# A change to a kernel

A Trainium2 kernel in raw Bass. Each change is traced through the code before it is run; then its result is given, and at the end why.

## The inputs

The reference program's inputs, by name, type and shape:

~~~text
L0_attn_hidden_states: float32 [1, 1024, 256]
L0_attn_ln1_w: float32 [256]
L0_attn_W_in: float32 [256, 770]
L0_attn_conv_w: float32 [4, 512]
L0_attn_conv_b: float32 [512]
L0_attn_dt_bias: float32 [2]
L0_attn_A_log: float32 [2]
L0_attn_D: float32 [2]
L0_attn_norm_w: float32 [256]
L0_attn_W_out: float32 [256, 256]
L0_attn_ln2_w: float32 [256]
L0_attn_w1: float32 [256, 1024]
L0_attn_w3: float32 [256, 1024]
L0_attn_w2: float32 [1024, 256]
L0_ffn_factors: float32 [8, 256, 256]
L0_ffn_bias: float32 [256]
L1_attn_W_Q: float32 [32, 256, 64]
L1_attn_W_K: float32 [8, 256, 64]
L1_attn_W_V: float32 [8, 256, 64]
L1_attn_W_O: float32 [8, 64, 256]
L1_ffn_gate_w: float32 [8, 256]
L1_ffn_w1: float32 [8, 704, 256]
L1_ffn_w3: float32 [8, 704, 256]
L1_ffn_w2: float32 [8, 256, 704]
~~~

## The kernel

This version passes the check below. Parts that the changes do not touch are left out, as marked.

~~~python
from contextlib import ExitStack
import numpy as np
import concourse.bass as bass
from concourse import mybir
F32 = mybir.dt.float32
F32R = mybir.dt.float32r
BF16 = mybir.dt.bfloat16
I32 = mybir.dt.int32
U32 = mybir.dt.uint32
ALU = mybir.AluOpType
ACT = mybir.ActivationFunctionType
AX_X = mybir.AxisListType.X
P = 128
T = 1024
TT = T // P
D = 256
# ... lines 17 to 21 left out
H_SSD = 2
# ... lines 23 to 30 left out
QH = 32 // HEADS
QKV = HEADS * DH
QB = QKV // P
E = 8
I = 704
IH = I // 2
IB = (I + P - 1) // P
ILAST = I - (IB - 1) * P
TOP = 2
TILES_MAX = TOP * T // P + E - 1
SLOT_TILES = E * TT + 1
SLOT_W = D + 4
MASK = -1.0e30
C_LN1, C_NORM, C_LN2, C_CONVW, C_CONVB, C_DTB, C_ALOG, C_D = 0, 2, 4, 6, 22, 26, 28, 30
N_SMALL = 32
C_IDENT, C_LE, C_GT, C_LT, C_ONES, C_NEGS, C_NEGA, C_IOTA = 0, 128, 256, 384, 512, 640, 768, 896
C_TOKEN = C_IOTA + 24
N_CONST = C_TOKEN + TT + 1
def build(nc, x_in, small_in, const_in, w_in, w_out, f_w13, f_w2, factors, ffn_bias, wq, wk, wv, wo,
          gate, m_w1, m_w3, m_w2, m_w2t, out):
    slots_in = nc.dram_tensor("expert_in", [SLOT_TILES * P, SLOT_W], F32, kind="Internal").ap()
    with ExitStack() as ctx:
        def sb(name, cols, dt=F32):
            return ctx.enter_context(nc.sbuf_tensor(name, [P, cols], dt))
        def sem(name):
            return ctx.enter_context(nc.semaphore(name))
        def view(tensor, start, *dims):
            n = int(np.prod(dims))
            a = tensor[:, start:start + n]
            if len(dims) == 2:
                return a.rearrange("p (a b) -> p a b", a=dims[0])
            if len(dims) == 3:
                return a.rearrange("p (a b c) -> p a b c", a=dims[0], b=dims[1])
            return a
        def overlay(name, below, cols):
            with ExitStack() as scope:
                if below:
                    scope.enter_context(nc.sbuf_tensor(name + "_below", [P, below], F32))
                return scope.enter_context(nc.sbuf_tensor(name, [P, cols], F32R))
        K_AT = 2 * E * KD * I - QB * T
        k_hi = view(overlay("k_hi", K_AT, QB * T), 0, QB, T)
        FAC_AT = -(-KD * N_IN // 8) * 8
        WQ_AT = FAC_AT + RANK * KD * D
        qkv_w = [view(overlay(name, below, 3 * KD * QKV), 0, 3, KD * QKV)
                 for name, below in (("qkv_w_hi", WQ_AT + KD * QKV), ("qkv_w_lo", FAC_AT + KD * D))]
        hT_lo = view(overlay("hT_lo", WQ_AT + QH * KD * QKV + KD * T, KD * T), 0, KD, T)
        A_AT = WQ_AT + QH * KD * QKV + 2 * KD * T
        ffn_a = [view(overlay(name, A_AT + i * FB * GW, FB * GW), 0, FB, GW) for i, name in enumerate(("ffn_a_hi", "ffn_a_lo"))]
        early = sb("early", 2 * E * KD * I)
# ... lines 80 to 85 stand in the diff
        fac_sb = view(early, at, RANK, KD * D); at += RANK * KD * D
        wq_sb = view(early, at, QH, KD * QKV); at += QH * KD * QKV
        zs = view(early, at, KD, T); kv_at = at; at += KD * T
        yg = view(early, at, KD, T); at += KD * T
        xpad = view(early, at, CONV_BLOCKS, T + TAPS - 1)
        at += CONV_BLOCKS * (T + TAPS - 1)
        cv = view(early, at, CONV_BLOCKS, T)
        at += CONV_BLOCKS * T
        assert at <= 2 * E * KD * I
        mixed_w = view(early, FAC_AT, KD, D)
        ffn_act = [early[:, i * GW:(i + 1) * GW] for i in range(2)]
        qkv_src = [early[:, c:c + KD * QKV] for c in (WQ_AT, kv_at, kv_at + KD * QKV)]
        ew1 = view(early, 0, E, KD * I)
        ew3 = view(early, E * KD * I, E, KD * I)
        at = 0
        fw13 = mid[:, at:at + 2 * KD * FF].rearrange("p (w k n) -> p w k n", w=2, k=KD); at += 2 * KD * FF
        fw2 = view(mid, at, FB, D); at += FB * D
# ... lines 103 to 109 stand in the diff
        sq = view(mid, at, 2, H_SSD * P); at += 4 * P
        state = view(mid, at, 2, H_SSD, P); at += 2 * H_SSD * P
        assert at <= E * IB * D
        qT = view(mid, 0, QB, T)
        v_sb = view(mid, 2 * QB * T, TT, QKV)
        ew2 = view(mid, 0, E, IB * D)
        q_hi, q_lo = (view(overlay(name, 5120 + i * QB * P, QB * P), 0, QB, P) for i, name in enumerate(("q_hi", "q_lo")))
        fw13_split = (view(overlay("ffn_w_hi", 2 * GW, 2 * KD * FF), 0, 2 * KD, FF), fw13_lo)
        fw2_split = (view(overlay("ffn_w2_hi", 2 * GW + 2 * KD * FF, FB * D), 0, FB, D), fw2_lo)
        work = sb("work", 7 * 1024)
        wo_sb = view(work, 6144, QB, D)
        sgate = [view(work, 0, GW), view(work, GW, GW)]
        at = 0
        xs = view(work, at, 2, SLOT_W); at += 2 * SLOT_W
        eg = view(work, at, 2, IH); at += I
        ea = view(work, at, 2, I); at += 2 * I
# ... lines 126 to 131 stand in the diff
        small = sb("small", N_SMALL)
        bias_sb = sb("bias_sb", D)
        gate_t = sb("gate_sb", KD * E); gate_sb = view(gate_t, 0, KD, E)
        ident_b = sb("ident_b", P, BF16)
        neg_s = sb("neg_s", H_SSD * P, BF16)
        neg_a = sb("neg_a", P, BF16)
        stats_t = sb("stats", TT * 6); stats = view(stats_t, 0, TT, 6)
        mv_t = sb("mv", TT * 2); mv = view(mv_t, 0, TT, 2)
        veps = sb("veps", TT); rstd = sb("rstd", TT)
        veps2 = sb("veps2", TT); rstd2 = sb("rstd2", TT)
# ... lines 142 to 147 stand in the diff
        dec_t = sb("dec", 2 * TT * H_SSD)
        dec = view(dec_t, 0, 2, TT, H_SSD)
        nmax = sb("nmax", TT * HEADS)
        psums = sb("psums", TT * HEADS)
        pinv = sb("pinv", TT * HEADS)
        rt_t = sb("rt", 8 * TT * E)
        prob_e, top_v, chosen = (view(rt_t, i * TT * E, TT, E) for i in range(3))
        onehot = view(rt_t, 3 * TT * E, TT, TOP, E)
        slot_e = view(rt_t, 5 * TT * E, TT, TOP, E)
        rank_e = view(rt_t, 7 * TT * E, TT, E)
        base_e = view(dts_t, 0, TT + 1, E)
        rs_t = sb("rs", 12 * TT)
        rs = [rs_t[:, i * TT:(i + 1) * TT] for i in range(12)]
        top_f = view(rs_t, 8 * TT, TT, TOP)
        slot_f = view(rs_t, 10 * TT, TT, TOP)
        top_i_t = sb("top_i", TT * 8, U32); top_i = view(top_i_t, 0, TT, 8)
        slot_i_t = sb("slot_i", TOP * TT, U32); slot_i = view(slot_i_t, 0, TT, TOP)
        ecmp = view(bias_sb, 0, 24, E)
        eid_f = bias_sb[:, 216:240]
        eid = sb("eid", 24, I32)
        region = sb("region", 24, I32)
        dest = top_i_t[:, 0:24]
        w_first, w_second = bias_sb[:, 0:24], bias_sb[:, 24:48]
        dest_now = slot_i_t[:, 0:2]
        w_now = rs_t[:, 0:2]
        hT_hi = view(overlay("hT_hi", 2 * TT * D, KD * T), 0, KD, T)
        hT_split = (hT_hi, hT_lo)
        with nc.sbuf_tensor("rows", [P, 2 * TT * D + KD * T + TT * SLOT_W], F32) as rows_t:
            x = view(rows_t, 0, TT, D)
            xn_t = rows_t[:, TT * D:2 * TT * D]
            xn = view(xn_t, 0, TT, D)
            hT_t = rows_t[:, 2 * TT * D:2 * TT * D + KD * T]
            hT = view(hT_t, 0, KD, T)
            slot_rows = view(rows_t, 2 * TT * D + KD * T, TT, SLOT_W); hh = slot_rows[:, :, 0:D]
        zT = view(hT_t, 1024, QB, P)
        routed_T = view(hT_t, 1536, 2, KD * P)
        probs = [work[:, b * 1024:(b + 1) * 1024] for b in range(3)] + [hT_t[:, 0:1024]]
        pT = [work[:, 3072:4096], work[:, 4096:5120], xn_t[:, 0:1024], xn_t[:, 1024:2048]]
        split_t = sb("split", 4 * KD * I, F32R)
        split_w = [[view(split_t, (w * 2 + part) * KD * I, KD, I) for part in range(2)] for w in range(2)]
        xsT_t = sb("xsT", 4 * D, F32R)
        xsT = [[view(xsT_t, (2 * part + b) * D, KD, P) for b in range(2)] for part in range(2)]
        ps = ctx.enter_context(nc.psum_tensor("ps", [P, 8, 512], F32))
        s_x = [sem(f"x_loaded{g}") for g in range(GROUPS)]
        s_ident = sem("identity_loaded")
        s_small, s_const, s_win, s_mixw, s_ffnw = (sem(n) for n in (
            "small_loaded", "const_loaded", "win_loaded", "wout_loaded", "ffnw_loaded"))
        s_fac, s_wq, s_kv, s_wo, s_gate = (sem(n) for n in (
            "factors_loaded", "wq_loaded", "kv_loaded", "wo_loaded", "gate_loaded"))
# ... lines 197 to 204 left out
        s_dtp, s_dtv, s_dta = sem("dt_proj"), sem("dt_vector"), sem("dt_scalar")
        s_decp, s_dec, s_dd = sem("decay_sum"), sem("decay_exp"), sem("decay_dt")
        s_ramp, s_front_tr, s_front_seg, s_front_g = (sem(n) for n in (
            "ramp", "chunk_transposed", "segments", "bc_product"))
# ... lines 209 to 266 left out
        def score_row(u):
            at = score_banks(u)
            return ps[:, at:at + 2, :].rearrange("p a b -> p (a b)")[:, 0:(u // HEADS + 1) * P]
# ... lines 270 to 276 left out
        def mixing_bank(t):
            at = (t % 2) * D
            return ps[:, 2 + t // 2 if t < GT else (t - GT) // 2, at:at + D]
# ... lines 280 to 283 left out
        def _(sp):
# ... lines 285 to 296 left out
            for e in range(E):
                sp.dma_start(slots_in[e * T:(e + 1) * T, :].rearrange("(t p) w -> p t w", p=P),
                             pad[:, :].unsqueeze(1).broadcast_to([P, TT, SLOT_W])).then_inc(s_padded, 16)
# ... lines 300 to 321 left out
            below_v = 2 * QB * T // (IB * D)
            for e in range(below_v):
                sp.dma_start(ew2[:, e, 0:(IB - 1) * D], m_w2[:, e]).then_inc(s_e2, 16)
            sp.wait_ge(s_pv, TT * HEADS // 2)
            for e in range(below_v, E):
                sp.dma_start(ew2[:, e, 0:(IB - 1) * D], m_w2[:, e]).then_inc(s_e2, 16)
            sp.dma_start(mid[0:ILAST, :].rearrange("p (e r) -> p e r", e=E)[:, :, (IB - 1) * D:],
# ... lines 329 to 334 left out
            sp.wait_ge(s_table, 1)
            sp.wait_ge(s_scat, TOP * TT * 16)
            for b in range(2):
                load_slots(b, b)
            with sp.Fori(0, LAST // 2 - 1) as j:
                for b in range(2):
                    sp.wait_ge(s_ext, 2 * j + b + 1)
                    sp.wait_ge(s_dest, 2 * j + b + 1)
                    load_slots(2 * j + b + 2, b)
            sp.wait_ge(s_ext, LAST - 1)
            sp.wait_ge(s_dest, LAST - 1)
            load_slots(LAST, 0)
            sp.wait_ge(s_eys, 16 * TILES_MAX)
        @block.gpsimd
        def _(pool):
            n_pool = [0]
            def link(ins):
                n_pool[0] += 1
                ins.then_inc(s_pool, 1)
                pool.wait_ge(s_pool, n_pool[0])
            nc.gpsimd.memset(mhalf[:, :], -0.5).then_inc(s_pool0, 1)
            nc.gpsimd.memset(xpad[:, :, 0:TAPS - 1], 0.0).then_inc(s_pool0, 1)
            pool.wait_ge(s_pool0, 2)
            nc.gpsimd.memset(pad[:, 0:D], 0.0)
            nc.gpsimd.memset(pad[:, D + 1:D + 2], -1.0)
            nc.gpsimd.memset(pad[:, D + 2:], 0.0)
            def by_head(a):
                return a.rearrange("p (h l) -> p h l", h=H_SSD)
            def along(a):
                return a.unsqueeze(2).broadcast_to([P, H_SSD, P])
            def rstds(ph, g):
                pool.wait_ge(s_var, norms_to(ph, g))
                c = slice(g * GT, (g + 1) * GT)
                nc.gpsimd.tensor_tensor(rstd[:, c], veps[:, c], mhalf[:, c], ALU.pow).then_inc(s_rstd, 1)
                if ph == PH_MIX:
                    pool.wait_ge(s_var2, g + 1)
                    nc.gpsimd.tensor_tensor(rstd2[:, c], veps2[:, c], mhalf[:, c],
                                            ALU.pow).then_inc(s_rstd2, 1)
            for g in range(GROUPS):
                rstds(PH_MIX, g)
            pool.wait_ge(s_const, 16)
            nc.gpsimd.tensor_copy(pad[:, D:D + 1], cst[:, C_TOKEN + TT:C_TOKEN + TT + 1]).then_inc(s_pad, 1)
            pool.wait_ge(s_fac, 16)
            for r in range(1, RANK):
                link(nc.gpsimd.tensor_tensor(fac_sb[:, 0], fac_sb[:, 0], fac_sb[:, r], ALU.add))
            nc.gpsimd.tensor_scalar(fac_sb[:, 0], fac_sb[:, 0], float(1.0 / np.sqrt(RANK)), None,
                                    ALU.mult).then_inc(s_fsum, 1)
            for c in range(TT):
                b = c % 2
                if c == 0:
# ... lines 385 to 392 stand in the diff
                if c >= 2:
                    pool.wait_ge(s_y, c - 1)
                    pool.wait_ge(s_st, c - 1)
                if c < TT - 1:
                    nc.gpsimd.tensor_tensor(by_head(ddx[:, b]), tok[:, b, 0:P].unsqueeze(1).broadcast_to([P, H_SSD, P]),
                                            along(dts[2][:, c, :]), ALU.mult).then_inc(s_ddx, 1)
                if c > 0:
                    pool.wait_ge(s_exp, c + 1)
                    nc.gpsimd.tensor_tensor(by_head(ce[:, b]), cv[:, 2:4, c * P:(c + 1) * P],
                                            by_head(decays[:, b, 2 * P:]), ALU.mult).then_inc(s_ce, 1)
            pool.wait_ge(s_yv, 1)
            nc.gpsimd.tensor_tensor(rstd2[:, :], veps2[:, :], mhalf[:, :], ALU.pow).then_inc(s_yr, 1)
            rstds(PH_FFN, 0)
            rstds(PH_FFN, 1)
            pool.wait_ge(s_f2hi, 1)
            for f in range(FB):
                nc.gpsimd.tensor_tensor(fw2_split[1][:, f], fw2[:, f], fw2_split[0][:, f].bitcast(F32),
                                        ALU.subtract).then_inc(s_f2lo, 1)
            for t in range(TT):
                pool.wait_ge(s_r2, t + 1)
                nc.gpsimd.tensor_tensor(x[:, t, :], x[:, t, :], xn[:, t, :], ALU.add).then_inc(s_xr, 1)
            pool.wait_ge(s_wq, 16)
            for r in range(1, QH):
                for a in range(4):
                    c = slice(a * KD * QKV // 4, (a + 1) * KD * QKV // 4)
                    ins = nc.gpsimd.tensor_tensor(wq_sb[:, 0, c], wq_sb[:, 0, c], wq_sb[:, r, c], ALU.add)
                if r < QH - 1:
                    link(ins)
            ins.then_inc(s_wqsum, 1)
            pool.wait_ge(s_gate, 32)
            for g in range(GROUPS):
                rstds(PH_FAC, g)
                for t in range(g * GT, (g + 1) * GT):
                    pool.wait_ge(s_hh, GT * (norms_to(PH_FAC, g) - 1) + t % GT + 1)
                    nc.gpsimd.tensor_tensor(x[:, t, :], x[:, t, :], bias_sb[:, :], ALU.add).then_inc(s_xb, 1)
                rstds(PH_ATT, g)
            def split_queries(m):
                i, pair = divmod(m, PAIRS)
                if m >= PAIRS:
                    pool.wait_ge(s_sc, 2 * (m - PAIRS) + 2)
                q = qT[:, pair, i * P:(i + 1) * P]
                nc.gpsimd.tensor_copy(q_hi[:, pair, :], q).then_inc(s_qhi, 1)
                pool.wait_ge(s_qhi, m + 1)
                nc.gpsimd.tensor_tensor(q_lo[:, pair, :], q, q_hi[:, pair, :].bitcast(F32),
                                        ALU.subtract).then_inc(s_qs, 1)
            pool.wait_ge(s_padded, (E + 1) * 16)
            pool.wait_ge(s_rstd, GROUPS * PH_MOE)
            pool.wait_ge(s_qa, scalar_fills(QB - 1))
            pool.wait_ge(s_qd, vector_fills(QB - 1))
# ... lines 442 to 482 left out
        def _(act):
            n_act = [0]
            def link(ins):
                n_act[0] += 1
                ins.then_inc(s_act, 1)
                act.wait_ge(s_act, n_act[0])
# ... lines 489 to 527 left out
            act.wait_ge(s_dtv, 1)
            nc.scalar.activation(dts[3], dts[3], ACT.Exp).then_inc(s_dta, 1)
            nc.scalar.activation(ea_log[:, :], small[:, C_ALOG:C_ALOG + H_SSD], ACT.Exp).then_inc(s_dta, 1)
            for q in range(CONV_BLOCKS, 2 * CONV_BLOCKS):
                projected(q)
            act.wait_ge(s_dtv, 2)
            nc.scalar.activation(dts[5], dts[4], ACT.Ln).then_inc(s_dta, 1)
# ... lines 535 to 538 left out
            nc.scalar.activation(dec_t[:, :], ps[:, 6, 0:2 * TT * H_SSD], ACT.Exp).then_inc(s_dec, 1)
            def squares(c):
# ... lines 541 to 543 left out
                nc.scalar.activation(sq[:, c % 2].rearrange("p (h l) -> p h l", h=H_SSD),
                                     yg[:, :, c * P:(c + 1) * P], ACT.Square).then_inc(s_sq, 1)
            def chunk(c):
# ... lines 547 to 551 left out
                act.wait_ge(s_front_seg, c + 1)
# ... lines 553 to 659 left out
            def weights_hi(e, w):
                nc.scalar.copy(split_w[w][0].rearrange("p k n -> p (k n)").unsqueeze(1),
# ... lines 662 to 706 left out
        def _(dve):
            n_dve = [0]
            def link(ins):
                n_dve[0] += 1
                ins.then_inc(s_dve, 1)
                dve.wait_ge(s_dve, n_dve[0])
            V = nc.vector
            def variances(ph, src, g, given=0):
                for t in range(g * GT + given, (g + 1) * GT):
                    if ph == PH_FFN:
                        dve.wait_ge(s_r2, t + 1)
                    elif ph == PH_FAC:
                        dve.wait_ge(s_x1, t + 1)
                    elif ph == PH_ATT:
                        dve.wait_ge(s_x2, t + 1)
                    ins = V.bn_stats(stats[:, t, :], src[:, t, :])
                link(ins)
                for t in range(g * GT, (g + 1) * GT):
                    ins = V.bn_aggr(mv[:, t, :], stats[:, t, :])
                link(ins)
                c = slice(g * GT, (g + 1) * GT)
                if ph == PH_FFN:
                    link(V.tensor_tensor(veps2[:, c], mv[:, c, 0], mv[:, c, 0], ALU.mult))
                    V.scalar_tensor_tensor(veps[:, c], mv[:, c, 1], EPS, veps2[:, c], ALU.add,
                                           ALU.add).then_inc(s_var, 1)
                else:
                    V.tensor_scalar(veps[:, c], mv[:, c, 1], EPS, None, ALU.add).then_inc(s_var, 1)
            def normalise(ph, src, g):
                dve.wait_ge(s_rstd, norms_to(ph, g))
                for t in range(g * GT, (g + 1) * GT):
                    if ph > 0:
                        dve.wait_ge(s_tr, norms_to(ph - 1, g))
                    if ph == PH_FFN:
                        V.tensor_scalar(hh[:, t, :], src[:, t, :], rstd[:, t:t + 1], None,
                                        ALU.mult).then_inc(s_hh, 1)
                    else:
                        V.tensor_scalar(hh[:, t, :], src[:, t, :], mv[:, t, 0:1], rstd[:, t:t + 1],
                                        ALU.subtract, ALU.mult).then_inc(s_hh, 1)
            for g in range(GROUPS):
                dve.wait_ge(s_x[g], 16)
                variances(PH_MIX, x, g)
            for g in range(GROUPS):
                c = slice(g * GT, (g + 1) * GT)
                dve.wait_ge(s_rstd, g + 1)
                link(V.tensor_tensor(veps2[:, c], rstd[:, c], rstd[:, c], ALU.mult))
                link(V.tensor_tensor(veps2[:, c], veps2[:, c], mv[:, c, 1], ALU.mult))
                V.tensor_scalar(veps2[:, c], veps2[:, c], EPS, None, ALU.add).then_inc(s_var2, 1)
                dve.wait_ge(s_rstd2, g + 1)
                link(V.tensor_tensor(rstd2[:, c], rstd2[:, c], rstd[:, c], ALU.mult))
                for t in range(g * GT, (g + 1) * GT):
                    V.tensor_scalar(hh[:, t, :], x[:, t, :], mv[:, t, 0:1], rstd2[:, t:t + 1],
                                    ALU.subtract, ALU.mult).then_inc(s_hh, 1)
            for t in range(TT):
                V.tensor_scalar(xn[:, t, :], x[:, t, :], mv[:, t, 0:1], rstd[:, t:t + 1],
                                ALU.subtract, ALU.mult)
            dve.wait_ge(s_const, 16)
            V.tensor_copy(ident_b[:, :], ident)
            for h in range(H_SSD):
                V.tensor_copy(neg_s[:, h * P:(h + 1) * P], cst[:, C_NEGS:C_NEGS + P])
            V.tensor_copy(neg_a[:, :], cst[:, C_NEGA:C_NEGA + P]).then_inc(s_cbf, 1)
            dve.wait_ge(s_small, 16)
            dve.wait_ge(s_mixw, 16)
            for k in range(KD):
                V.tensor_scalar(wout_sb[:, k, :], wout_sb[:, k, :], small[:, C_NORM + k:C_NORM + k + 1], None,
                                ALU.mult).then_inc(s_wn, 1)
            def row(c):
                return small[:, c:c + H_SSD].unsqueeze(1).broadcast_to([P, TT, H_SSD])
            dve.wait_ge(s_dtp, 1)
            link(V.tensor_tensor(dts[6], ps[:, 6, 64:64 + TT * H_SSD].rearrange("p (t h) -> p t h", h=H_SSD),
                                 row(C_DTB), ALU.add))
            V.scalar_tensor_tensor(dts_t[:, 48:64], dts_t[:, 96:112], -1.0, dts_t[:, 96:112], ALU.mult,
                                   ALU.min).then_inc(s_dtv, 1)
            def convolve(g):
                dve.wait_ge(s_evac, (g + 1) * CONV_BLOCKS)
                for k in range(TAPS - 1):
                    for c in range(CONV_BLOCKS):
                        if k:
                            dve.wait_ge(s_conv, (g * (TAPS - 1) + k - 1) * CONV_BLOCKS + c + 1)
                        a = cv[:, c, g * GW:(g + 1) * GW]
                        V.scalar_tensor_tensor(a, xpad[:, c, k + g * GW:k + (g + 1) * GW],
                                               small[:, C_CONVW + 4 * c + k:C_CONVW + 4 * c + k + 1], a,
                                               ALU.mult, ALU.add).then_inc(s_conv, 1)
            convolve(0)
            dve.wait_ge(s_dta, 1)
            V.tensor_scalar(dts[4], dts[3], 1.0, None, ALU.add).then_inc(s_dtv, 1)
            dve.wait_ge(s_dtv, 2)
            link(V.tensor_scalar(dts[7], dts[4], -1.0, None, ALU.add))
            link(V.tensor_scalar(dts[8], dts[7], 0.0, None, ALU.is_equal))
            link(V.tensor_tensor(dts[7], dts[7], dts[8], ALU.add))
            link(V.reciprocal(dts[9], dts[7]))
            dve.wait_ge(s_dta, 3)
            link(V.tensor_tensor(dts[9], dts[9], dts[5], ALU.mult))
            link(V.tensor_tensor(dts[9], dts[9], dts[8], ALU.add))
            link(V.tensor_tensor(dts[9], dts[9], dts[3], ALU.mult))
            V.scalar_tensor_tensor(dts_t[:, 0:16], dts_t[:, 96:112], 0.0, dts_t[:, 144:160], ALU.max,
# ... lines 802 to 809 stand in the diff
            def masked(c):
                b = c % 2
                dve.wait_ge(s_front_g, c + 1)
                dve.wait_ge(s_exp, c + 1)
                if c >= 2:
                    dve.wait_ge(s_y, c - 1)
                for h in range(H_SSD):
                    last = V.scalar_tensor_tensor(
                        mt[:, b, h * P:(h + 1) * P], ps[:, 1, h * P:(h + 1) * P], dts[0][:, c, h:h + 1],
                        decays[:, b, h * P:(h + 1) * P], ALU.mult, ALU.mult)
                last.then_inc(s_mt, 1)
            def ffn_w_lo(f):
                dve.wait_ge(s_fwhi, f + 1)
                c = slice(f * P, (f + 1) * P)
                V.tensor_tensor(fw13_split[1][:, :, c], fw13.rearrange("p w k n -> p (w k) n")[:, :, c],
                                fw13_split[0][:, :, c].bitcast(F32), ALU.subtract).then_inc(s_fwlo, 1)
            masked(0)
            for c in range(TT):
                b = c % 2
                if c < TT - 1:
                    masked(c + 1)
                    dve.wait_ge(s_st, c + 1)
                    for h in range(H_SSD):
                        if c == 0:
                            last = V.tensor_copy(state[:, 1, h], ps[:, 5, h * P:(h + 1) * P])
                        else:
                            dve.wait_ge(s_state, c)
                            last = V.scalar_tensor_tensor(state[:, 1 - b, h], state[:, b, h], dec[:, 1, c, h:h + 1],
                                                          ps[:, 5, h * P:(h + 1) * P], ALU.mult, ALU.add)
                    last.then_inc(s_state, 1)
                dve.wait_ge(s_y, c + 1)
                for h in range(H_SSD):
                    ins = V.scalar_tensor_tensor(
                        yg[:, h, c * P:(c + 1) * P], cv[:, 0, c * P:(c + 1) * P], small[:, C_D + h:C_D + h + 1],
                        ps[:, 3 + b, h * P:(h + 1) * P], ALU.mult, ALU.add)
                link(ins)
                V.tensor_tensor(yg[:, :, c * P:(c + 1) * P], yg[:, :, c * P:(c + 1) * P],
                                zs[:, :, c * P:(c + 1) * P], ALU.mult).then_inc(s_yg, 1)
                if c:
                    ffn_w_lo(c - 1)
            ffn_w_lo(FB - 1)
            dve.wait_ge(s_ss, TT)
            V.tensor_scalar(veps2[:, :], ps[:, 7, 0:TT], 1.0 / D, EPS, ALU.mult, ALU.add).then_inc(s_yv, 1)
            dve.wait_ge(s_yr, 1)
            def mixer_residual(t):
                dve.wait_ge(s_mo, t - t % 2 + 2)
                V.scalar_tensor_tensor(xn[:, t, :], mixer_bank(t), rstd2[:, t:t + 1], xn[:, t, :],
                                       ALU.mult, ALU.add).then_inc(s_r2, 1)
            def feature_major_lo(ph, g):
                dve.wait_ge(s_hT, norms_to(ph, g))
                c = slice(g * GW, (g + 1) * GW)
                for k in range(KD):
                    hi = hT_hi[:, k, c].bitcast(F32)
                    if ph == PH_FFN:
                        last = V.scalar_tensor_tensor(hT_lo[:, k, c], ps[:, k, :], small[:, C_LN2 + k:C_LN2 + k + 1],
                                                      hi, ALU.mult, ALU.subtract)
                    else:
                        last = V.tensor_tensor(hT_lo[:, k, c], ps[:, k, :], hi, ALU.subtract)
                last.then_inc(s_hTlo, 1)
            def qkv_w_lo(j):
                dve.wait_ge(s_pwhi, j + 1)
                V.tensor_tensor(qkv_w[1][:, j, :], qkv_src[j], qkv_w[0][:, j, :].bitcast(F32),
                                ALU.subtract).then_inc(s_pwlo, 1)
            def act_lo(q):
                dve.wait_ge(s_ahi, q + 1)
                V.tensor_tensor(ffn_a[1][:, q % FB, :], ffn_act[q % 2], ffn_a[0][:, q % FB, :].bitcast(F32),
                                ALU.subtract).then_inc(s_alo, 1)
# ... lines 877 to 930 left out
            for q in range(FILLS):
# ... lines 932 to 938 left out
                if is_k(q):
                    dve.wait_ge(s_qa, scalar_fills(q))
                    hi, lo = k_parts(q)
                    V.tensor_tensor(lo, ps[:, 2 + q % 6, :], hi.bitcast(F32), ALU.subtract).then_inc(s_qd, 1)
# ... lines 943 to 959 left out
            iota_e = iota[:, 0:E].unsqueeze(1).broadcast_to([P, TOP, E])
# ... lines 961 to 965 left out
            def route_normalise(t):
                dve.wait_ge(s_rstd, GROUPS * PH_MOE + t + 1)
                V.tensor_scalar(hh[:, t, :], x[:, t, :], mv[:, t, 0:1], rstd[:, t:t + 1],
                                ALU.subtract, ALU.mult).then_inc(s_hh, 1)
# ... lines 970 to 973 left out
            def route_choice(t):
# ... lines 975 to 980 left out
                link(V.tensor_tensor(onehot[:, t], iota_e, top_f[:, t, :].unsqueeze(2).broadcast_to([P, TOP, E]),
# ... lines 982 to 990 left out
            def route_slots(t):
# ... lines 992 to 996 left out
                link(V.tensor_tensor(slot_e[:, t], onehot[:, t],
                                     rank_e[:, t, :].unsqueeze(1).broadcast_to([P, TOP, E]), ALU.mult))
# ... lines 999 to 1023 left out
            link(V.tensor_tensor(prob_e, rs[9].unsqueeze(2).broadcast_to([P, E, TT]),
                                 rs[8].unsqueeze(1).broadcast_to([P, E, TT]), ALU.is_gt))
            link(V.tensor_reduce(rs[9], prob_e, AX_X, ALU.add))
            link(V.tensor_tensor_scan(rs[8], cst[:, C_ONES:C_ONES + E], rs[9], 0.0, ALU.mult, ALU.add))
            link(V.tensor_tensor(ecmp, iota.unsqueeze(2).broadcast_to([P, 24, E]),
                                 rs[8].unsqueeze(1).broadcast_to([P, 24, E]), ALU.is_ge))
            link(V.tensor_reduce(eid_f, ecmp, AX_X, ALU.add))
            link(V.tensor_tensor(ecmp, ecmp, rs[9].unsqueeze(1).broadcast_to([P, 24, E]), ALU.mult))
# ... lines 1032 to 1034 left out
            link(V.scalar_tensor_tensor(first_tile, eid_f, float(TT), first_tile, ALU.mult, ALU.subtract))
# ... lines 1036 to 1042 left out
            def expert_xT(i, b):
                dve.wait_ge(s_xhi, i + 1)
                V.tensor_tensor(xsT[1][b], ps[:, 7, 0:D].rearrange("p (k t) -> p k t", k=KD), xsT[0][b].bitcast(F32),
                                ALU.subtract).then_inc(s_exT, 1)
# ... lines 1047 to 1052 left out
            def weights_lo(i, w, e):
                dve.wait_ge(s_whi[w], i + 1)
                hi, lo = (a.rearrange("p k n -> p (k n)").unsqueeze(1) for a in split_w[w])
                V.tensor_tensor(lo, (ew1, ew3)[w][:, bass.ds(e, 1), :], hi.bitcast(F32),
                                ALU.subtract).then_inc(s_wlo[w], 1)
# ... lines 1058 to 1100 left out
        def _(pe):
            mm = nc.tensor.matmul
            def transposes(ph, g):
                before = norms_to(ph, g) - 1
                if before:
                    pe.wait_ge(s_hT, before)
                lo_before = sum(p in (PH_FFN, PH_ATT) for p, _ in NORMS[:before])
                if lo_before:
                    pe.wait_ge(s_hTlo, lo_before)
                for t in range(g * GT, (g + 1) * GT):
                    pe.wait_ge(s_hh, GT * before + t % GT + 1)
                    for k in range(KD):
                        last = nc.tensor.transpose(ps[:, k, (t % GT) * P:(t % GT + 1) * P],
                                                   hh[:, t, k * P:(k + 1) * P], ident)
                last.then_inc(s_tr, 1)
            pe.wait_ge(s_ident, 16)
            transposes(PH_MIX, 0)
            transposes(PH_MIX, 1)
            pe.wait_ge(s_const, 16)
            pe.wait_ge(s_win, 16)
            for q, (g, fb) in enumerate(IN_FILLS):
                if q < 2 * CONV_BLOCKS and q % CONV_BLOCKS == 0:
                    pe.wait_ge(s_hT, g + 1)
                if q == CONV_BLOCKS:
                    for t in range(TT):
                        for k in range(KD):
                            last = mm(ps[:, 6, 64 + H_SSD * t:64 + H_SSD * (t + 1)], hT[:, k, t * P:(t + 1) * P],
                                      win_sb[:, k, 6 * P:], start=(k == 0), stop=(k == KD - 1))
                    last.then_inc(s_dtp, 1)
                if q >= 4:
                    pe.wait_ge(s_evac, q - 3)
                for k in range(KD):
                    last = mm(ps[:, 2 + q % 4, :], win_sb[:, k, fb * P:(fb + 1) * P],
                              hT[:, k, g * GW:(g + 1) * GW], start=(k == 0), stop=(k == KD - 1))
                last.then_inc(s_proj, 1)
            pe.wait_ge(s_dtv, 4)
            da = dts_t[:, 16:32]
            mm(ps[:, 6, 0:16], gt_m, da, start=True, stop=True)
            mm(ps[:, 6, 16:32], ones, da, start=True, stop=True).then_inc(s_decp, 1)
            def front(c):
                cols = slice(c * P, (c + 1) * P)
                if c == 0:
                    pe.wait_ge(s_cbf, 1)
                    pe.wait_ge(s_evac, len(IN_FILLS))
                if c in (0, GT):
                    pe.wait_ge(s_xbc, (c // GT + 1) * CONV_BLOCKS)
                if c >= 1:
                    pe.wait_ge(s_tok, c)
                for k in range(2):
                    last = nc.tensor.transpose(ps[:, 0, k * P:(k + 1) * P], cv[:, k, cols], ident)
                last.then_inc(s_front_tr, 1)
# ... lines 1152 to 1161 stand in the diff
            def back(c):
                b = c % 2
                if c >= 1:
                    pe.wait_ge(s_state, c)
                if c < TT - 1:
                    pe.wait_ge(s_ddx, c + 1)
                    mm(ps[:, 5, 0:2 * P], tok[:, b, P:2 * P], ddx[:, b], start=True, stop=True).then_inc(s_st, 1)
                pe.wait_ge(s_mt, c + 1)
                if c >= 2:
                    pe.wait_ge(s_yg, c - 1)
                last = mm(ps[:, 3 + b, 0:2 * P], tok[:, b, 0:P], mt[:, b], start=True, stop=(c == 0))
                if c:
                    pe.wait_ge(s_ce, c)
                    for h in range(H_SSD):
                        last = mm(ps[:, 3 + b, h * P:(h + 1) * P], state[:, b, h], ce[:, b, h * P:(h + 1) * P],
                                  start=False, stop=(h == 1))
                last.then_inc(s_y, 1)
            def square_sum(c):
                pe.wait_ge(s_sq, c + 1)
                for h in range(H_SSD):
                    last = mm(ps[:, 7, c:c + 1], sq[:, c % 2, h * P:(h + 1) * P], ones[:, 0:1],
                              start=(h == 0), stop=(h == 1))
                last.then_inc(s_ss, 1)
            front(0)
            for c in range(TT):
                if c < TT - 1:
                    front(c + 1)
                back(c)
                if c:
                    square_sum(c - 1)
            square_sum(TT - 1)
            pe.wait_ge(s_wn, KD)
            for t in range(TT):
                for k in range(KD):
                    last = mm(mixer_bank(t), yg[:, k, t * P:(t + 1) * P], wout_sb[:, k, :],
                              start=(k == 0), stop=(k == KD - 1))
                last.then_inc(s_mo, 1)
            transposes(PH_FFN, 0)
            def mixing(g):
                pe.wait_ge(s_fsum, 1)
                pe.wait_ge(s_hT, norms_to(PH_FAC, g))
                for t in range(g * GT, (g + 1) * GT):
                    for k in range(KD):
                        last = mm(mixing_bank(t), hT[:, k, t * P:(t + 1) * P], mixed_w[:, k, :],
                                  start=(k == 0), stop=(k == KD - 1))
                    last.then_inc(s_mx, 1)
            pe.wait_ge(s_ffnw, 32)
            pe.wait_ge(s_r2, TT)
            for g in range(GROUPS):
                pe.wait_ge(s_hT, norms_to(PH_FFN, g))
                for f in range(FB):
# ... lines 1213 to 1216 left out
                    for w in range(2):
                        for part, (pw, ph) in enumerate(W_PARTS):
                            if f == 0 and ph:
                                pe.wait_ge(s_hTlo, g + 1)
                            for k in range(KD):
                                last = mm(ps[:, 2 + 2 * w + q % 2, :],
                                          fw13_split[pw][:, w * KD + k, f * P:(f + 1) * P],
                                          hT_split[ph][:, k, g * GW:(g + 1) * GW],
                                          start=(part == 0 and k == 0), stop=(part == 2 and k == KD - 1))
                    last.then_inc(s_gu, 1)
                transposes(*((PH_FFN, 1) if g == 0 else (PH_FAC, 0)))
                for t in range(g * GT, (g + 1) * GT):
# ... lines 1229 to 1235 left out
                    for part, (pw, pa) in enumerate(W_PARTS):
                        if t % GT == 0 and pa:
                            pe.wait_ge(s_alo, (g + 1) * FB)
                        for f in range(FB):
                            last = mm(ps[:, 6 + t % 2, 0:D], ffn_a[pa][:, f, (t % GT) * P:(t % GT + 1) * P],
                                      fw2_split[pw][:, f, :], start=(part == 0 and f == 0),
                                      stop=(part == 2 and f == FB - 1))
# ... lines 1243 to 1245 left out
            for q in range(GROUPS * 12):
# ... lines 1247 to 1265 left out
                for part, (pw, ph) in enumerate(W_PARTS):
                    if j == 0 and ph:
                        pe.wait_ge(s_hTlo, GROUPS + g + 1)
                    for k in range(KD):
                        ends = dict(start=(part == 0 and k == 0), stop=(part == 2 and k == KD - 1))
                        if j < 8:
                            at = k * QKV + (j % 4) * P
                            last = mm(bank, qkv_w[pw][:, j // 4, at:at + P], hT_split[ph][:, k, g * GW:(g + 1) * GW],
                                      **ends)
                        else:
                            t = g * GT + j - 8
                            last = mm(bank, hT_split[ph][:, k, t * P:(t + 1) * P],
# ... lines 1278 to 1281 left out
            def scores(m):
# ... lines 1283 to 1290 left out
                for h in range(2):
                    mm(ps[:, banks[h] + diag, c:c + P], ident_b[:, :], neg_a[:, :], start=True, stop=True, skip_group_check=True)
                for part, (q, k) in enumerate(((q_hi, k_hi), (q_lo, k_hi), (q_hi, k_lo))):
                    for a in range(diag + 1):
                        w = min((i + 1) * P - a * 512, 512)
                        for h in range(2):
                            half = slice(h * DH, (h + 1) * DH)
                            last = mm(ps[:, banks[h] + a, 0:w], q[half, pair, :], k[half, pair, a * 512:a * 512 + w],
                                      start=(part == 0 and a < diag), stop=(part == 2), skip_group_check=True)
                            if part == 2 and a == diag:
# ... lines 1301 to 1310 left out
            def attended(m):
# ... lines 1312 to 1315 left out
                for j in range(i + 1):
                    for h in range(2):
                        n = 2 * pair + h
                        last = mm(ps[h * DH:(h + 1) * DH, 6 + i % 2, pair * P:(pair + 1) * P],
# ... lines 1320 to 1322 left out
            def attention_out(i):
                pe.wait_ge(s_zT, i + 1)
                for c in range(QB):
                    last = mm(ps[:, 6 + i % 2, 0:D], zT[:, c, :], wo_sb[:, c, :], start=(c == 0), stop=(c == QB - 1))
# ... lines 1327 to 1333 left out
            def route_logits(i):
                pe.wait_ge(s_rTc, i + 1)
                for k in range(KD):
                    last = mm(ps[:, 6 + i % 2, D:D + E], routed_T[:, i % 2, k * P:(k + 1) * P], gate_sb[:, k, :],
                              start=(k == 0), stop=(k == KD - 1))
                last.then_inc(s_lg, 1)
            def route_counts(i):
                pe.wait_ge(s_chosen, i + 1)
                mm(ps[:, 6 + i % 2, D + E:D + 2 * E], lt_m, chosen[:, i, :], start=True, stop=True)
                mm(ps[:, 6 + i % 2, D + 2 * E:D + 3 * E], ones, chosen[:, i, :], start=True, stop=True).then_inc(s_cnt, 1)
# ... lines 1344 to 1370 left out
            def expert_up(i, b):
                pe.wait_ge(s_exT, i + 1)
                for w, done in enumerate((s_eg, s_eu)):
                    pe.wait_ge(s_wlo[w], i + 1)
                    for a in range(2):
                        for k in range(KD):
                            for px, pw in PARTS:
                                last = mm(ps[:, 2 * w + a, 0:IH], xsT[px][b][:, k, :],
# ... lines 1379 to 1381 left out
            def expert_aT(i, b):
                pe.wait_ge(s_ea, i + 1)
                for c in range(IB):
# ... lines 1385 to 1388 left out
            def expert_down(i, b, first=False):
# ... lines 1390 to 1394 left out
                we = ew2[:, bass.ds(e, 1), :].rearrange("p e (c n) -> p (e c) n", c=IB)
                for c in range(IB):
                    w = min(P, I - c * P)
                    last = mm(ps[:, 6, 0:D], eaT[0:w, b, c, :], we[0:w, c, :], start=(c == 0), stop=(c == IB - 1))
# ... lines 1399 to 1423 left out
def constants():
    c = np.zeros((P, N_CONST), np.float32)
# ... lines 1426 to 1428 left out
    c[:, C_GT:C_GT + P] = r[:, None] > r[None, :]
    c[:, C_LT:C_LT + P] = r[:, None] < r[None, :]
    c[:, C_ONES:C_ONES + P] = 1.0
# ... lines 1432 to 1436 left out
def kernel(**inputs):
# ... lines 1438 to 1444 left out
    small = np.concatenate(
# ... lines 1446 to 1448 left out
        + [np.broadcast_to(a[n][None, :], (P, H_SSD)) for n in ("L0_attn_dt_bias", "L0_attn_A_log", "L0_attn_D")],
# ... lines 1450 to 1456 left out
    full = (IB - 1) * P
    data = {
# ... lines 1459 to 1466 left out
        "ffn_bias": np.broadcast_to(a["L0_ffn_bias"][None, :], (P, D)),
# ... lines 1468 to 1474 left out
        "m_w2": w2[:, :full].reshape(E, IB - 1, P, D).transpose(2, 0, 1, 3).reshape(P, E, full // P * D),
# ... lines 1476 to 1487 left out
~~~

## The check

Each version is built for the chip and then run in the instruction-level simulator with its race detector on. The run must end, and the outputs must be finite and agree with the reference within bounds. A version can fail by a data race, a semaphore race, a deadlock, NaN or inf, wrong values, a read of memory that it has not written, or a refusal by the build. The simulator fills memory that was never written with NaN and refuses most reads of bytes that still belong to an earlier tile.

## Change 1, to the kernel above

~~~diff
--- before.py
+++ after.py
@@ -80,6 +80,8 @@
         k_lo = view(overlay("k_lo", QB * T, QB * T), 0, QB, T)
         fw13_lo = view(overlay("ffn_w_lo", 0, 2 * KD * FF), 0, 2 * KD, FF)
         fw2_lo = view(overlay("ffn_w2_lo", 2 * KD * FF, FB * D), 0, FB, D)
+        ramp = [view(overlay(f"ramp{b}", E * IB * D - (2 - b) * 2 * H_SSD * P, 2 * H_SSD * P), 0, 2, H_SSD * P)
+                for b in range(2)]
         mid = sb("mid", E * IB * D)
         at = 0
         win_sb = view(early, at, KD, N_IN); at += FAC_AT
@@ -103,7 +105,7 @@
         wout_sb = view(mid, at, KD, D); at += KD * D
         tok = view(mid, at, 2, 2 * P); at += 4 * P
         ddx = view(mid, at, 2, H_SSD * P); at += 4 * P
-        ramp = view(mid, at, 2, H_SSD * P); at += 4 * P
+        at += 4 * P
         decays = view(mid, at, 2, 4 * P); at += 8 * P
         mt = view(mid, at, 2, H_SSD * P); at += 4 * P
         ce = view(mid, at, 2, H_SSD * P); at += 4 * P
@@ -126,6 +128,8 @@
         eaT = view(work, at, 2, IB, P); at += 2 * IB * P
         ey = view(work, at, 2, D); at += 2 * D
         assert at <= 7 * 1024
+        cst_r = overlay("cst_r", 0, N_CONST)
+        gt_r, ones_r = cst_r[:, C_GT:C_GT + P], cst_r[:, C_ONES:C_ONES + P]
         cst = sb("cst", N_CONST)
         ident, le_m, gt_m, lt_m, ones = (cst[:, c:c + P] for c in (C_IDENT, C_LE, C_GT, C_LT, C_ONES))
         iota = cst[:, C_IOTA:C_IOTA + 24]
@@ -142,6 +146,7 @@
         mhalf = sb("mhalf", TT)
         idle_act = veps2
         pad = sb("pad", SLOT_W)
+        da_split = view(overlay("da_split", 3 * TT * H_SSD, 2 * TT * H_SSD), 0, TT, 2, H_SSD)
         dts_t = sb("dts", 10 * TT * H_SSD)
         dts = [view(dts_t, i * TT * H_SSD, TT, H_SSD) for i in range(10)]
         ea_log = sb("ea_log", H_SSD)
@@ -385,8 +390,10 @@
                     pool.wait_ge(s_dtv, 4)
                 if c >= 2:
                     pool.wait_ge(s_front_seg, c - 1)
-                nc.gpsimd.tensor_tensor(by_head(ramp[:, b]), le_m.unsqueeze(1).broadcast_to([P, H_SSD, P]),
-                                        along(dts[1][:, c, :]), ALU.mult).then_inc(s_ramp, 1)
+                nc.gpsimd.tensor_tensor(ramp[b].rearrange("p a (h l) -> p (a h) l", h=H_SSD),
+                                        le_m.unsqueeze(1).broadcast_to([P, 2 * H_SSD, P]),
+                                        da_split[:, c].rearrange("p a h -> p (a h)").bitcast(F32).unsqueeze(2)
+                                        .broadcast_to([P, 2 * H_SSD, P]), ALU.mult).then_inc(s_ramp, 1)
                 if c == 0:
                     pool.wait_ge(s_dd, 1)
                 pool.wait_ge(s_tok, c + 1)
@@ -802,8 +809,10 @@
                                    ALU.add).then_inc(s_dtv, 1)
             dve.wait_ge(s_dtv, 3)
             link(V.tensor_scalar(ea_log[:, :], ea_log[:, :], -1.0, None, ALU.mult))
-            V.tensor_tensor(dts[1], dts[0], ea_log[:, :].unsqueeze(1).broadcast_to([P, TT, H_SSD]),
-                            ALU.mult).then_inc(s_dtv, 1)
+            link(V.tensor_tensor(dts[1], dts[0], ea_log[:, :].unsqueeze(1).broadcast_to([P, TT, H_SSD]), ALU.mult))
+            link(V.tensor_copy(da_split[:, :, 0, :], dts[1]))
+            V.tensor_tensor(da_split[:, :, 1, :], dts[1], da_split[:, :, 0, :].bitcast(F32),
+                            ALU.subtract).then_inc(s_dtv, 1)
             convolve(1)
             dve.wait_ge(s_dec, 1)
             V.tensor_tensor(dts[2], dec[:, 0], dts[0], ALU.mult).then_inc(s_dd, 1)
@@ -1152,10 +1161,13 @@
                 pe.wait_ge(s_ramp, c + 1)
                 if c >= 1:
                     pe.wait_ge(s_exp, c)
-                rmp = ramp[:, c % 2]
-                mm(ps[:, 2, 0:2 * P], gt_m, rmp, start=True, stop=False)
+                rmp = ramp[c % 2]
+                for part in range(2):
+                    mm(ps[:, 2, 0:2 * P], gt_r, rmp[:, part, :], start=(part == 0), stop=False)
                 mm(ps[:, 2, 0:2 * P], ident_b[:, :], neg_s[:, :], start=False, stop=True)
-                mm(ps[:, 2, 2 * P:4 * P], ones, rmp, start=True, stop=True).then_inc(s_front_seg, 1)
+                for part in range(2):
+                    last = mm(ps[:, 2, 2 * P:4 * P], ones_r, rmp[:, part, :], start=(part == 0), stop=(part == 1))
+                last.then_inc(s_front_seg, 1)
                 if c >= 1:
                     pe.wait_ge(s_mt, c)
                 mm(ps[:, 1, 0:2 * P], cv[:, 1, cols], cv[:, 2:4, cols], start=True, stop=True).then_inc(s_front_g, 1)
~~~

### Trace

1. The hunks, in order.
 - Hunk 1: two F32R overlays `ramp0` and `ramp1`, placed relative to the start of `mid`.
 - Hunk 2: the old F32 `ramp` becomes an unused gap in `mid`.
 - Hunk 3: `cst_r`, an F32R overlay of `cst`, with slices `gt_r` and `ones_r`.
 - Hunk 4: `da_split`, an F32R overlay over `dts_t`, 48 columns in.
 - Hunk 5: the Pool ramp product now covers two parts times two heads, reads `da_split` and increments `s_ramp`.
 - Hunk 6: DVE adds a copy and a subtract. The fourth `s_dtv` increment moves to the subtract.
 - Hunk 7: the PE segment and total products in bank 2 become two F32R matmuls each. `s_front_seg` moves to the last.

2. Placement of the ramps. `mid` has E*IB*D = 8*6*256 = 12288 columns. One ramp is 2*2*128 = 512 columns. For b=0 the offset is 12288-1024 = 11264, and for b=1 it is 11776. The calls `ffn_w_lo(c - 1)` for c=1..7 followed by `ffn_w_lo(FB - 1)` imply FB=8 and FF=1024. `fw13` then takes 0..4096, `fw2` ends at 6144, `wout_sb` at 6656, `tok` at 7168, `ddx` at 7680 and the gap at 8192. After it `decays` ends at 9216, `mt` at 9728, `ce` at 10240, `sq` at 10752 and `state` at 11264. Does `state` run into `ramp0`? It ends exactly where `ramp0` starts, and `ramp1` ends at 12288, the end of `mid`. There is no overlap.

3. Can another user of columns 11264..12288 be live at the same time? `v_sb` covers 8192..12288 and is filled in the QKV phase. Its producer matmuls come after all `front` calls on PE, and PE completes matmuls in order, so the ramps have been read. The `ew2` loads for e=5..7 wait for `s_pv`, which is later still. The loads for e<5 end at column 7424. The last-block load is issued after the `s_pv` wait. This region is quiet during the mixer.

4. Overlay alignment. `FAC_AT` is rounded to 8 columns, so offsets appear to be wanted in 32-byte units. `da_split` lies 48 columns in, which is 192 bytes, or 6*32. The ramps start at 45056 and 47104 bytes, both multiples of 32. `cst_r` has nothing below it and starts where `cst` starts. Every overlay is released before its host is allocated and ends within it, so the peak space does not grow.

5. What does `da_split` overwrite? Columns 48..80 are `dts[3]` and `dts[4]`. ACT reads `dts[3]` in place for Exp and reads `dts[4]` for Ln, its third `s_dta` increment. DVE passes `dve.wait_ge(s_dta, 3)` before the products. DVE's last read of `dts[3]` is `V.tensor_tensor(dts[9], dts[9], dts[3], ALU.mult)`, which is linked. Both are dead before the copy. `base_e` reuses columns 0..72 only in routing. The printed lines show no later reader of `dts[3]` or `dts[4]`.

6. The DVE chain. The Trainium skill's VectorE page says that the per-op DRAIN does not make a same-engine read after write safe and that a semaphore removes the stale read. The write of `dts[1]` is linked, then the copy to part 0 is linked, and only then does the subtract read both. `s_dtv` still gets exactly four increments: the smaller of the softplus input and its negation, plus one, softplus result, subtract. At 4, `dts[1]` is complete for PE's `da` and both split parts are complete for Pool. Shapes are [P,8,2] on every operand. One F32R output holds the rounded value and the other the remainder, computed from `.bitcast(F32)` of the rounded one, so their sum restores nearly all of the mantissa.

7. The Pool instruction, c=0. It waits for `s_dtv` 4, having already waited for `s_const` 16. The output is [P,2,(2 128)] regrouped to [P,4,128] with step 128. `le_m` is broadcast to [P,4,128]. `da_split[:, c]` is [P,2,2], flattened to 4 contiguous values in order part, head, and broadcast likewise. The orders agree. All operands are in SBUF. Multiplying a rounded value by 0 or 1 keeps it representable. Pool already writes F32R in `q_hi`.

8. Reuse of a ramp. At c=2 Pool waits for `s_front_seg` 1, which now rises on the last of PE's five bank 2 matmuls for chunk 0. PE matmuls complete in program order, so the four that read `ramp0` are finished. At c=7 it waits for 6, meaning chunk 5, the previous user of `ramp1`. PE in turn waits for `s_ramp` c+1. Counts remain one per chunk, so no cycle appears.

9. Accumulation in bank 2. Part 0 on columns 0..255 starts the group and clears the bank's bits, part 1 adds, and the bf16 mask product adds and stops. Next, part 0 on columns 256..511 starts again: the bits of 0..255 are cleared but their data stays, and that group is finished. Part 1 adds onto bits which part 0 has just set. The result is gt*(hi+lo) plus the mask, and ones*(hi+lo). That is correct under the skill's PSUM rules. ACT's read of the bank follows `act.wait_ge(s_front_seg, c + 1)`, and PE's next write waits for `s_exp` c.

10. Operand types. `gt_r` with `rmp` and `ones_r` with `rmp` are both F32R pairs, so no matmul mixes F32 with F32R. Each moving slice is 256 contiguous columns and the output fits half a bank.

11. Who writes `cst_r`? No hunk does; the bytes arrive by the constants load into `cst`. That load is left out, but it cannot name a tensor that did not exist before. PE waits for `s_const` 16 before its first use, so by address the bytes are present and ordered. The constants involved are 0.0 and 1.0, exact in any rounded form. Would a builder check object that an F32R operand has no rounding producer? Every other F32R operand shown with its writer is written under its own F32R name, so this is the one departure. The Trainium skill does not say that such a check exists. By address the read finds defined memory and right values; the acceptance of the alias stays a risk.

12. Names and leftovers. The tensors are `ramp0` and `ramp1`, and the semaphore is `ramp`, so there is no clash. The printed users of `ramp` are Pool and PE, and both are updated to `ramp[b]` and `ramp[c % 2]`. Uses of `ramp` in left-out lines cannot be seen.

13. Weighing. Placement, reuse, the DVE links, the PSUM flags and precision all hold. The riskiest new access is PE's read of `gt_r` and `ones_r` through `cst_r`, closed for order by `pe.wait_ge(s_const, 16)` and for value by the exact 0 and 1 constants. If anything fails, a build refusal over that unrounded alias is the likeliest form. The forecast is a pass.

Verdict before the run: it passes the check (chance of passing: 73 in 100).

### Result

The version read memory that it had not written, or went out of bounds.

~~~text
RuntimeError: Attempt to read data for sbuf tensor cst_r (id: 38) accessed memory that's potentially conflicting with
  - cst (line 54, 
~~~

## Trying a fix

The message stops a read of SBUF tensor `cst_r` because its bytes conflict with `cst`; line 54, the `sb` helper, belongs to `cst`, and the rest is cut. Change 1 set this off with `cst_r = overlay("cst_r", 0, N_CONST)`. The constants are loaded as `cst`, and no printed instruction writes `cst_r`. PE then reads `gt_r` and `ones_r` while the bytes belong to `cst`; `s_const` orders the load but does not transfer them. `ramp` and `da_split` are written under their own names. A repair needs an F32R tensor with a writer. The printed allocations leave little SBUF, but the old ramp gap, columns 7680 to 8192 of `mid`, holds both 128-column matrices. DVE can copy them there before `s_cbf`, which PE already awaits.

~~~diff
--- before.py
+++ after.py
@@ -83,4 +83,6 @@
         ramp = [view(overlay(f"ramp{b}", E * IB * D - (2 - b) * 2 * H_SSD * P, 2 * H_SSD * P), 0, 2, H_SSD * P)
                 for b in range(2)]
+        cst_r = overlay("cst_r", 2 * KD * FF + FB * D + KD * D + 8 * P, 2 * P)
+        gt_r, ones_r = cst_r[:, 0:P], cst_r[:, P:2 * P]
         mid = sb("mid", E * IB * D)
         at = 0
@@ -129,6 +131,4 @@
         ey = view(work, at, 2, D); at += 2 * D
         assert at <= 7 * 1024
-        cst_r = overlay("cst_r", 0, N_CONST)
-        gt_r, ones_r = cst_r[:, C_GT:C_GT + P], cst_r[:, C_ONES:C_ONES + P]
         cst = sb("cst", N_CONST)
         ident, le_m, gt_m, lt_m, ones = (cst[:, c:c + P] for c in (C_IDENT, C_LE, C_GT, C_LT, C_ONES))
@@ -768,4 +768,6 @@
                                 ALU.subtract, ALU.mult)
             dve.wait_ge(s_const, 16)
+            V.tensor_copy(gt_r, gt_m)
+            V.tensor_copy(ones_r, ones)
             V.tensor_copy(ident_b[:, :], ident)
             for h in range(H_SSD):
~~~

PE now reads 256 F32R columns that DVE wrote under the same tensor, and `s_cbf` rises on a later DVE copy, so order and ownership both hold. No semaphore count or space peak changes. The overlay spans 7680 to 7936 inside the unused gap; `k_lo` covers it only in the later QKV phase, as it covers `tok` and `ddx`. The remaining risks are an unseen user of that gap and a fault in the new segment products that the first stop hid. Chance of passing: 86 in 100.

The patched version passed the check.

The run confirms that copies written and read as `cst_r` satisfy the check, and that the new products pass; the patched version was not run on a chip. The patch removes the read across tensor names and keeps the whole F32R split. The PE products get the same 0.0 and 1.0 values as in change 1, so the patch answers the checker and mends no arithmetic. It costs two DVE copies and 256 columns of the old gap. That the constants are loaded as `cst` rests on a left-out line.

## Why change 1 failed

The rule comes from the result: the simulator judges a read by the tensor that owns the bytes, not by address alone. Before the change the matmuls read `gt_m` and `ones`, both views of `cst`, and that protected them.

On a chip likely only the checker objects (not run). By the code the address is the same, the load is ordered by `s_const`, and the values are 0.0 and 1.0.

The trace in hindsight. Step 11 went wrong. It asked the right question, answered "No hunk does", and then closed on "By address the read finds defined memory and right values". It assumed that the simulator judges a read by address and value, although the check as stated also refuses bytes that still belong to an earlier tile. The step even observed that every other F32R operand with a visible writer is written under its own name. `q_hi` and `da_split` show that pattern, and `cst_r` breaks it.

Step 13 repeated the error: order and value do hold as it says, but they do not settle which tensor owns the bytes. It expected a build refusal as the likeliest failure, and the forecast of a pass was wrong. Step 4 is right about the alignment and space of `cst_r`; ownership was left to step 11.

Step 2 held the means of the cure. Its sum puts the gap at columns 7680 to 8192 of `mid`, and the patched version keeps its two copied matrices there.

To carry over. When a change adds a second tensor name over bytes that another tensor owns, such as an F32R overlay of a loaded F32 buffer, find a write under the new name, of every byte that is read, before the first read. A semaphore on the load and matching addresses do not satisfy this simulator.
